# A change to a kernel

A Trainium2 kernel in Tile. Each change is traced through the code before it is run; then its result is given, and at the end why.

## The inputs

The reference program's inputs, by name, type and shape:

~~~text
L0_attn_x: float32 [2, 1024, 512]
L0_attn_wq: float32 [512, 512]
L0_attn_bq: float32 [512]
L0_attn_wk: float32 [512, 512]
L0_attn_bk: float32 [512]
L0_attn_wv: float32 [512, 512]
L0_attn_bv: float32 [512]
L0_attn_wo: float32 [512, 512]
L0_attn_bo: float32 [512]
L0_ffn_W_router: float32 [512, 8]
L0_ffn_W_gate: float32 [512, 1376]
L0_ffn_W_up: float32 [512, 1376]
L0_ffn_W_down: float32 [1376, 512]
L0_ffn_sA_gate: float32 [512, 8]
L0_ffn_sB_gate: float32 [8, 1376]
L0_ffn_sA_up: float32 [512, 8]
L0_ffn_sB_up: float32 [8, 1376]
L0_ffn_sA_down: float32 [1376, 8]
L0_ffn_sB_down: float32 [8, 512]
L0_ffn_A_gate: float32 [8, 512, 8]
L0_ffn_B_gate: float32 [8, 8, 1376]
L0_ffn_A_up: float32 [8, 512, 8]
L0_ffn_B_up: float32 [8, 8, 1376]
L0_ffn_A_down: float32 [8, 1376, 8]
L0_ffn_B_down: float32 [8, 8, 512]
L0_ffn_expert_bias: float32 [8]
~~~

## The kernel

This version passes the check below. Parts that the changes do not touch are left out, as marked.

~~~python
from contextlib import ExitStack
from itertools import cycle
import concourse.bass as bass
import concourse.tile as tile
from concourse import mybir
from concourse.bass import ts
from concourse.masks import make_identity
from concourse._compat import with_exitstack
F32 = mybir.dt.float32
AF = mybir.ActivationFunctionType
ALU = mybir.AluOpType
AX = mybir.AxisListType
P = 128
# ... lines 14 to 41 left out
):
    nc = tc.nc
    PSUM = bass.MemoryType.PSUM
# ... lines 45 to 47 left out
    NT, D = x.shape
    DFF = w_gate.shape[1]
    E = w_router.shape[1]
    LR = a_gate.shape[1]
    RANK = LR // (E + 1)
    ER = E * RANK
    SCALE = 1.0 / RANK
    DK = D // N_HEADS
    HPC = P // DK
    NC = D // P
    NTILE = NT // P
    TB = 512
    TPB = TB // P
    NBATCH = 2
    TPBATCH = NTILE // NBATCH
    BT = NT // NBATCH
    FULL = DFF // P
    NP = FULL // 2
    REST = DFF - FULL * P
    RC = slice(FULL * P, DFF)
    SG = P // 32
    HD = D // 2
    UT = TB // 2
# ... lines 71 to 76 stand in the diff
        return stack.enter_context(tc.tile_pool(name=name, bufs=bufs, reuse_waits="tile", **k))
    const = pool(ctx, "const")
    dram = ctx.enter_context(tc.tile_pool(name="dram", bufs=1, space=DRAM))
    slots = pool(ctx, "slots")
    def slot(k, shape, name):
        return slots.tile([P, *shape], F32, tag=f"s{k}", name=name)
    h_dram = [[dram.tile([2, P, 4, UT], F32, name=f"h_dram{b}_{j}") for j in range(NP)] for b in range(NBATCH)]
    r_dram = [dram.tile([2, REST, 2, UT], F32, name=f"r_dram{b}") for b in range(NBATCH)]
    q_dram = [[dram.tile([2, P, 4, UT], F32, name=f"q_dram{b}_{j}") for j in range(NPQ)] for b in range(NBATCH)]
    kvo_dram = [dram.tile([P, NC, D], F32, name=f"kvo_dram{b}") for b in range(NBATCH)]
    ffn_stack = ExitStack()
    ffn = pool(ffn_stack, "ffn")
    xnT = [[slot(2 * b + i, [2, BT], f"xnT{b}_{i}") for i in range(2)] for b in range(NBATCH)]
    def xt(b, c, cols):
        return xnT[b][c // 2][:, c % 2, cols]
    p2_stack = ExitStack()
    p2 = pool(p2_stack, "p2")
    p2w = pool(p2_stack, "p2w", bufs=2)
    p1_stack = ExitStack()
    p1 = pool(p1_stack, "p1", side="right")
    p1w = pool(p1_stack, "p1w", bufs=2, side="right")
    ident = const.tile([P, P], F32, name="ident")
# ... lines 99 to 107 stand in the diff
    nc.scalar.dma_start(out=wk_sb[:, :, D:], in_=by_chunk(w_router))
    bk_sb = p1.tile([P, D], F32, name="bk_sb")
    nc.scalar.dma_start(out=bk_sb, in_=bk.partition_broadcast(P))
    for c in range(NC):
        nc.sync.dma_start(out=wk_sb[:, c, 0:D], in_=wkT[ts(c, P), :])
# ... lines 113 to 123 stand in the diff
    with nc.allow_non_contiguous_dma("one column for each chunk"):
        nc.sync.dma_start(out=bv_sb, in_=bv.rearrange("(c p) -> p c", p=P))
    bq_sb = p2.tile([P, NC], F32, name="bq_sb")
    nc.sync.dma_start(out=bq_sb, in_=bq)
    n_sa = 2 * NC + FULL + 1
    n_sat = (n_sa + SG - 1) // SG
    sat = const.tile([P, n_sat, P], F32, name="sat")
    sa = p1.tile([P, n_sat * SG, 32], F32, name="sa")
    ones = p1.tile([P, P], F32, name="ones")
    nc.gpsimd.memset(ones, 1.0)
    ksd = []
    for b in range(NBATCH):
        t = p2.tile([P, 2, NC, 32], F32, name=f"ksd{b}")
        nc.gpsimd.memset(t, 0.0)
        ksd.append(t)
    nc.gpsimd.memset(sa, 0.0)
    agu_sb = p2.tile([P, NC, 2 * ER], F32, name="agu_sb")
    def gather_factors():
        for i in range(2):
            nc.gpsimd.tensor_copy(sa[:, i * NC : (i + 1) * NC, 0:RANK], a_in[:, :, i, ER:LR])
            nc.gpsimd.tensor_copy(agu_sb[:, :, i * ER : (i + 1) * ER], a_in[:, :, i, 0:ER])
        nc.gpsimd.tensor_copy(sa[:, 2 * NC : 2 * NC + FULL, 0:RANK], ad_sb[:, 0:FULL, ER:LR])
        nc.gpsimd.tensor_copy(sa[0:REST, 2 * NC + FULL, 0:RANK], ad_sb[0:REST, FULL, ER:LR])
    before = p2.tile([P, E, E], F32, name="before")
    nc.gpsimd.memset(before, 0.0)
    for e in range(1, E):
        nc.gpsimd.memset(before[:, e, 0:e], 1.0)
    spread = p2.tile([P, 2, P], F32, name="spread")
    def make_spread():
        for c in range(SG):
            rows = slice(c * 32, (c + 1) * 32)
            for g in range(2):
                nc.gpsimd.tensor_copy(
                    spread[rows, g, :].rearrange("p (h k) -> p h k", k=DK),
                    ident[rows, :]
# ... lines 159 to 175 stand in the diff
        for i in range(first, first + n):
            st = p1w.tile([P, nc.vector.BN_STATS_DIM], F32, tag="st", name=f"st{i}")
# ... lines 178 to 259 stand in the diff
                nc.vector.tensor_copy(
# ... lines 261 to 266 stand in the diff
            )
        def values(self):
            self.kvd = p1.tile([P, NC, P], F32, tag="kvd", name=f"kvd{self.b}")
            nc.gpsimd.memset(self.kvd, 0.0)
            pv = self.bank(f"pv{self.b}", [P, NC, P])
            for c in range(NC):
                for m in range(NC):
                    nc.tensor.matmul(
                        pv[:, c, :], wv_sb[:, m, ts(c, P)], self.gt[:, m, ts(c, P)], start=(m == 0), stop=(m == NC - 1)
                    )
            for h in range(HPC):
                rows = slice(h * DK, (h + 1) * DK)
                nc.vector.tensor_add(self.kvd[rows, :, rows], self.ksr[rows, :, rows], pv[rows, :, rows])
        def outputs(self, chunks):
            for c in chunks:
                po = self.bank(f"pko{self.b}_{c}")
                nc.tensor.matmul(po, self.kvd[:, c, :], wo_sb[:, c, :], start=True, stop=True)
                nc.scalar.copy(self.gt[:, c, :], po)
            if chunks[-1] == NC - 1:
                nc.sync.dma_start(out=kvo_dram[self.b], in_=self.gt)
    def shared_factors(i):
        pa = bank(f"psa{i}")
# ... lines 289 to 292 left out
    def route(n):
        sc = p2.tile([P, TPB, E], F32, tag="sc", name=f"sc{n}")
        nc.scalar.activation(sc, lg[n], AF.Sigmoid)
        bi = p2.tile([P, TPB, E], F32, tag="bi", name=f"bi{n}")
        nc.vector.tensor_add(bi, sc, eb_sb.unsqueeze(1).to_broadcast([P, TPB, E]))
        sh = [P, TPB, E, E]
        bj = bi.unsqueeze(2).to_broadcast(sh)
        be = bi.unsqueeze(3).to_broadcast(sh)
        gt = p2.tile(sh, F32, tag="gt", name=f"gt{n}")
        nc.vector.tensor_tensor(gt, bj, be, ALU.is_gt)
        eq = p2.tile(sh, F32, tag="eq", name=f"eq{n}")
        nc.vector.tensor_tensor(eq, bj, be, ALU.is_equal)
        nc.vector.tensor_mul(eq, eq, before.unsqueeze(1).to_broadcast(sh))
        nc.vector.tensor_add(gt, gt, eq)
        rank = p2.tile([P, TPB, E], F32, tag="rank", name=f"rank{n}")
        nc.vector.tensor_reduce(rank, gt, AX.X, ALU.add)
        ws = p2.tile([P, TPB, E], F32, name=f"ws{n}")
        nc.vector.scalar_tensor_tensor(ws, rank, TOP_K - 0.5, sc, ALU.is_lt, ALU.mult)
        sm = p2.tile([P, TPB], F32, tag="sm", name=f"sm{n}")
        nc.vector.tensor_reduce(sm, ws, AX.X, ALU.add)
        nc.vector.tensor_scalar_add(sm, sm, DIV_EPS)
        nc.vector.reciprocal(sm, sm)
        nc.vector.tensor_scalar_mul(sm, sm, SCALE)
        nc.vector.tensor_mul(ws, ws, sm.unsqueeze(2).to_broadcast([P, TPB, E]))
        return ws
    def spread_weights(n):
        wx = p2.tile([P, TPB, 2, ER], F32, tag="wx", name=f"wx{n}", bufs=2)
        for t in range(TPB):
            nc.gpsimd.tensor_copy(
                wx[:, t, :, :].rearrange("p i (e r) -> p i e r", r=RANK),
                ws[n][:, t, :].unsqueeze(1).unsqueeze(3).to_broadcast([P, 2, E, RANK]),
            )
        return wx
    def weights_across(n, wx):
        pw = bank(f"pw{n}")
        for t in range(TPB):
            nc.tensor.transpose(pw[:, ts(t, P)], wx[:, t, :, :].rearrange("p i r -> p (i r)"), ident)
# ... lines 330 to 352 stand in the diff
        t = slot(8, [4, 2, HD], "wq_sums")
        a = wq_sb.rearrange("p (k2 k) (m2 m) -> p k2 k m2 m", k=2, m=HD)
        a11, a12, a21, a22 = (a[:, k2, :, m2, :] for m2 in range(2) for k2 in range(2))
        wqs.extend((None, a11, a12, t[:, 3], a22, t[:, 0], t[:, 1], t[:, 2]))
        nc.vector.tensor_add(t[:, 0], a21, a22)
        yield
        nc.vector.tensor_sub(t[:, 1], t[:, 0], a11)
        yield
        nc.vector.tensor_sub(t[:, 2], a11, a21)
# ... lines 362 to 439 stand in the diff
        for c in range(NPQ):
            if b == 0:
                for k in (c, c + NPQ):
                    for g in range(2):
                        q[k, g] = p2w.tile([P, TB], F32, tag=f"qt{k}{g}", name=f"qt{k}{g}", bufs=1)
            else:
                t = slot(4 + c, [4, TB], f"qt1_{c}")
                for i, k in enumerate((c, c + NPQ)):
                    for g in range(2):
                        q[k, g] = t[:, 2 * i + g, :]
        qt.update({(b, k, g): v for (k, g), v in q.items()})
        two = range(NPQ)
        def product(p, banks, start=True):
            for c in two:
                for k in range(2):
                    nc.tensor.matmul(
                        banks[c], wqs[p][:, k, ts(c, P)], tsum[b][p][:, k, :], start=(start and k == 0),
                        stop=(k == 1), skip_group_check=True,
                    )
        def elu(k, g, src=None):
            v = q[k, g]
            src = v if src is None else src
            eq = p2w.tile([P, TB], F32, tag="tmp", name=f"eq{b}_{k}_{g}", bufs=3)
            nc.vector.tensor_scalar(eq, src, bq_sb[:, k : k + 1], 0.0, ALU.add, ALU.min)
            nc.scalar.activation(v, src, AF.Relu, bias=bq_sb[:, k : k + 1])
            nc.scalar.activation(eq, eq, AF.Exp)
            later(lambda: nc.vector.tensor_add(v, v, eq))
        def hook(name):
            for f in hooks.get(name, ()):
                f()
        def pair(name):
            return [bank(f"{name}{b}_{c}") for c in two]
        p2 = pair("pqx")
        product(2, p2)
        hook("P2")
        up = pair("pqu")
        product(1, up)
        for c in two:
# ... lines 478 to 496 stand in the diff
        for c in two:
            nc.vector.tensor_add(u4[c], u4[c], low[c])
        for c in two:
            elu(c + NPQ, 1)
        hook("P7")
        product(3, up, start=False)
        flush()
        for c in two:
            elu(c, 1, up[c])
        hook("P3")
        product(4, low, start=False)
        flush()
        for c in two:
            nc.vector.tensor_add(u2[c], u2[c], low[c])
        for c in two:
            elu(c + NPQ, 0)
        flush()
        hook("P4")
    pending = []
    def later(f):
        pending.append(f)
    def flush():
        while pending:
            pending.pop(0)()
    def low_rank_in(n):
        b, g = divmod(n, 2)
        cols = ts(g, TB)
# ... lines 524 to 528 left out
    def denominators(b):
# ... lines 530 to 535 left out
        den = ffn.tile([P, TB], F32, tag="den", name=f"den{b}")
# ... lines 537 to 556 left out
    def load_weights(j):
        ws = []
# ... lines 559 to 574 left out
        for i, w in enumerate((b_gate, b_up)):
            for k in range(SG):
                nc.sync.dma_start(
                    out=sb[k * 32 : k * 32 + RANK, i, :, :],
                    in_=w[ER:LR, 0 : 2 * NP * P].rearrange("r (h n) -> r h n", h=2)[:, :, ts(j, P)],
                )
        wsum[j] = (ws, sb)
    def fold_pe(j, i, tags=()):
        sb = wsum[j][1]
        pf = []
        for k in range(NC):
            rows = slice(k * 32, k * 32 + RANK)
            name = f"pf{i}_{j}_{k}"
            pf.append(spare_bank(tags[k], name) if tags else bank(name))
            nc.tensor.matmul(pf[k][:, 0 : 2 * P], sat[rows, i, :], sb[rows, i, :, :], start=True, stop=True)
        return pf
    def fold_adds(j, i, pf):
        t = wsum[j][0][i]
        v = t.rearrange("p s (k m) -> p s k m", m=P)
        for k in range(NC):
            at = v[:, k // 2 : k // 2 + 7 : 6, k % 2, :]
            nc.vector.tensor_add(at, at, pf[k][:, 0 : 2 * P].rearrange("p (h m) -> p h m", h=2))
    def fold_sums(j, i):
        t = wsum[j][0][i]
        nc.vector.tensor_add(t[:, S1, :], t[:, A21, :], t[:, A22, :])
        nc.vector.tensor_sub(t[:, S3, :], t[:, A11, :], t[:, A21, :])
# ... lines 601 to 618 stand in the diff
        shared_factors(i)
    p1_stack.close()
    tsp = pool(ctx, "tsp", side="right")
    load_weights(0)
    wx = [spread_weights(n) for n in range(2)]
    for n in range(2):
# ... lines 625 to 635 stand in the diff
            fold_sums(j, i)
        return f
    RA = P // 2
    RB = REST - RA
    def rest_cols(i):
        return slice(i * RA, (i + 1) * RA), slice(P + i * RB, P + (i + 1) * RB)
    def rest_weights():
        both = slot(7, [8, 2 * P], "w_rest").rearrange("p s n -> p (s n)")
        wide = P + 2 * RB
        t = both[:, 0 : NC * wide].rearrange("p (c n) -> p c n", n=wide)
        sb = both[:, NC * wide : (NC + 1) * wide].rearrange("p (i n) -> p i n", i=2)
        bd = both[0 : 2 * ER, (NC + 1) * wide : (NC + 2) * wide]
        nc.gpsimd.memset(bd, 0.0)
        for i, (w, bw) in enumerate(((w_gate, b_gate), (w_up, b_up))):
            rows = slice(i * ER, (i + 1) * ER)
            for at, f in zip(rest_cols(i), (slice(FULL * P, FULL * P + RA), slice(FULL * P + RA, DFF))):
                nc.sync.dma_start(out=t[:, :, at], in_=by_chunk(w)[:, :, f])
                nc.gpsimd.tensor_copy(bd[rows, at], bgu_sb[rows, f])
            for k in range(SG):
                nc.sync.dma_start(out=sb[k * 32 : k * 32 + RANK, i, :], in_=bw[ER:LR, RC])
        return t, sb, bd
    def fold_rest(i):
        t, sb, _ = w_rest
# ... lines 659 to 666 left out
    def rest(b, between=(None, None)):
        t, _, bd = w_rest
        spare = [f"qt{k}{g}" for k in range(NC) for g in range(2)]
        blk = [ts(g, TB) for g in range(2)]
        def gated_rows(ps, first, n, g, dst):
            h, v = (
                p2w.tile([P, TB], F32, tag=spare.pop(0), name=f"{n_}{b}_{g}_{dst.start}", bufs=1) for n_ in ("hr", "ur")
# ... lines 674 to 684 left out
        ps = bank(f"pr{b}_2")
# ... lines 686 to 696 left out
        for g in range(2):
            ps = bank(f"pr{b}_{g}")
# ... lines 699 to 723 left out
    TH = TB // 2
    def sums_of_four(eng, src, to):
        b11, b12 = src[:, :, 0, 0:TH], src[:, :, 0, TH:TB]
        b21, b22 = src[:, :, 1, 0:TH], src[:, :, 1, TH:TB]
# ... lines 728 to 741 left out
    def token_sums_1(eng, b):
        t = xnT[b][0][:, :, TB:BT].rearrange("p k (h n) -> p k h n", n=TH)
        b11, b21 = tsum[b][1][:, 0], tsum[b][1][:, 1]
# ... lines 745 to 750 left out
    def inner_weight_sums(eng, j, ps):
        w = [t.rearrange("p s (k m) -> p s k m", m=P) for t in wsum[j][0]]
        if ps == (3,):
            slots_ = slice(5, 6)
            to = [w[k // 2][:, A21 : A21 + 1, k % 2] for k in range(4)]
        else:
            one = ps == (2,)
            slots_ = slice(1, 2) if one else slice(0, 6, 2)
            wi = p3.tile([P, 1, 4, P], F32, tag="wi2", name=f"wi2_{j}") if one else slot(5, [4, 4, P], f"wi{j}")
            to = [wi[:, 0 : len(ps), k] for k in range(4)]
        g, u = (t[:, slots_] for t in w)
        for f in (
            lambda: eng.tensor_add(to[0], u[:, :, 0], u[:, :, 1]),
            lambda: eng.tensor_sub(to[1], to[0], g[:, :, 0]),
            lambda: eng.tensor_sub(to[2], g[:, :, 0], u[:, :, 0]),
            lambda: eng.tensor_sub(to[3], g[:, :, 1], to[1]),
        ):
            f()
            yield
        for i, p in enumerate(ps):
            WI[j, p] = {1: g[:, i, 0], 2: g[:, i, 1], 3: to[3][:, i], 4: u[:, i, 1],
                        5: to[0][:, i], 6: to[1][:, i], 7: to[2][:, i]}
    def held(name, k):
        return ps_pool[0].tile([P, TB], F32, tag=f"held{k}", name=name)
    def spare_bank(tag, name):
        return ps_pool[0].tile([P, TB], F32, tag=tag, name=name)
    class Inner:
# ... lines 778 to 783 left out
        def a(self):
            self.r = [u_tile(f"r{m}_{self.name}") for m in range(2)]
            ab, x_ = (
                ps_pool[0].tile([P, 2, TH], F32, tag=f"{t}{self.n % 2}", name=f"{t}{self.name}") for t in ("ab", "x")
# ... lines 788 to 814 left out
    def unit(j, b, hooks={}):
        ws = wsum[j][0]
# ... lines 817 to 825 left out
        def product(p, m, k, start=False):
            nc.tensor.matmul(
                pb[m], ws[m][:, A_OF[p], ts(k, P)], tsum[b][p][:, k, :], start=start, stop=True, skip_group_check=True
            )
# ... lines 830 to 841 left out
        def add(eng, to, t, v, ms=(0, 1)):
            for m in ms:
                eng.tensor_add(to[m], t[m], v[m])
        def at(name):
            for f in hooks.get(name, ()):
                f()
# ... lines 848 to 928 left out
        py = [held(f"y{m}_{tag}", m) for m in range(2)]
# ... lines 930 to 962 left out
    def fold_down(js, at, rest=False):
# ... lines 964 to 975 left out
        def sums():
            for (f, v), p in zip(to, pf):
                nc.vector.tensor_add(v, v, p[0 : v.shape[0], :])
            for j in js:
                block_diffs(wd[j])
            if rest:
                for t, w in ((wdr_diff, wdr), (bd_diff, bd_sb)):
                    nc.gpsimd.tensor_sub(t, w[:, 0:HD], w[:, HD:D])
        return products, sums
    def load_kvo(b):
        ws = []
        for j in range(NPQ):
# ... lines 988 to 996 left out
            ws.append(t)
        return ws
    def load_last():
        sb = tsp.tile([P, D], F32, name="sb_d")
        for k in range(SG):
            nc.sync.dma_start(out=sb[k * 32 : k * 32 + RANK, :], in_=b_down[ER:LR, :])
        wdr = tsp.tile([REST + 1, D], F32, name="wdr")
        nc.sync.dma_start(out=wdr[0:REST, :], in_=w_down[RC, :])
        nc.sync.dma_start(out=wdr[REST : REST + 1, :], in_=b_down[LR : LR + 1, :])
        bd = tsp.tile([2 * ER, D], F32, name="bd_sb")
        for i in range(2):
            nc.sync.dma_start(out=bd[i * ER : (i + 1) * ER, :], in_=b_down[0:ER, :])
        diffs = [tsp.tile([w.shape[0], HD], F32, name=n) for w, n in ((wdr, "wdr_diff"), (bd, "bd_diff"))]
        return sb, wdr, bd, *diffs
    sb_d, wdr, bd_sb, wdr_diff, bd_diff = load_last()
    low_rank_in(2)
    low_rank_in(3)
    denominators(1)
# ... lines 1015 to 1020 stand in the diff
    ps8.close()
    p2_stack.close()
# ... lines 1023 to 1045 stand in the diff
    def load_feature(u, i):
        at = RING[(NF * u + i) % len(RING)]
        t = (slots if at[0] == "s" else tsp).tile([P, 8, UT], F32, tag=at, name=f"f{u}_{i}")
        b, s = divmod(u, 2)
        nc.sync.dma_start(out=t[:, 0:4, :], in_=h_dram[b][i][s] if i < NP else q_dram[b][i - NP][s])
        feats[u, i] = t
# ... lines 1052 to 1058 left out
    def next_pair(j):
        pf = {}
        def pe(i):
            return lambda: pf.update({i: fold_pe(j, i, FREE[i])})
        def adds(i):
            return lambda: fold_adds(j, i, pf.pop(i))
        def sums(eng, *ps):
            return lambda: list(inner_weight_sums(eng, j, ps))
        last = {}
        def last_sums(n):
            def f():
                g = last.setdefault(0, inner_weight_sums(nc.vector, j, (1, 5, 6)))
                for _ in range(n):
                    next(g, None)
            return f
        return (
            {"6c": [pe(0)], "1d": [adds(0)], "6d": [pe(1)], "7": [adds(1)]},
            {"6c": [lambda: fold_sums(j, 0)], "2c": [lambda: fold_sums(j, 1), sums(nc.gpsimd, 3)],
             "3b": [sums(nc.gpsimd, 2), last_sums(2)], "3d": [last_sums(3)]},
        )
    for j in range(NP - 1):
# ... lines 1080 to 1087 stand in the diff
    load_down(3, "t3")
    folds = [
        fold_down((1, 3), FREE[0]), fold_down((), ("x1",), rest=True), fold_down((0, 2), FREE[0]),
        fold_down((4,), ("x0", "x1")),
    ]
    unit(NP - 1, 0, {"6c": [folds[0][0]], "1d": [folds[0][1]], "6d": [folds[1][0]], "7": [folds[1][1]]})
# ... lines 1094 to 1098 left out
    unit(NP - 1, 1, {
        "6c": [folds[2][0]], "1d": [folds[2][1]],
        "3b": [lambda: feature_sums(0, 0)], "3c": [folds[3][0]], "3d": [folds[3][1]],
        "w": [lambda: feature_sums(0, 1)], "end": [lambda: feature_sums(0, 2), flush],
# ... lines 1103 to 1105 left out
    tags = cycle(("ab0", "ab1", "x0", "x1"))
# ... lines 1107 to 1123 left out
    def load_unit(u):
# ... lines 1125 to 1129 left out
        for g in range(2):
            t = p4w.tile([P, NQ, D], F32, tag=f"xr{g}", name=f"xr{u}_{g}")
            first = b * BT + g * TB + s * UT
# ... lines 1133 to 1135 left out
    def emit_unit(u, loaded, last):
        hr, xr = loaded
        b, s = divmod(u, 2)
        ps = {
# ... lines 1140 to 1180 left out
        def tmp(name):
# ... lines 1182 to 1193 left out
        for pp in ((2, 7), (3, 4)):
            for p in pp:
                g, w, _ = left[p]
                for q in range(NQ):
                    term(p, q, hr[:, g, ts(q, P)], w)
            for q in range(NQ):
                for p in pp:
                    g, _, w = left[p]
                    rows = slice(g * ER, (g + 1) * ER)
                    term(p, q, had[rows, ts(q, P)], w[rows, :], stop=True)
        for t, d, p in ((x1, d1, 2), (x2, d2, 7), (x2, d1, 7), (x1, d2, 3), (x2, d1, 4)):
# ... lines 1205 to 1207 left out
            first = first1 if t is x1 else first2
# ... lines 1209 to 1220 left out
def _laid_out(inputs):
    import numpy as np
    a = {k: np.asarray(v) for k, v in inputs.items()}
    at = {k[len("L0_attn_"):]: v for k, v in a.items() if k.startswith("L0_attn_")}
# ... lines 1225 to 1251 left out
def kernel(**inputs):
# ... lines 1253 to 1255 left out
    shape = np.asarray(inputs["L0_attn_x"]).shape
    nc = bacc.Bacc("TRN2", target_bir_lowering=False, num_devices=1)
    arrays, args = {}, []
    for name, a in _laid_out(inputs).items():
        a = np.ascontiguousarray(a)
        arrays[f"in_{name}_dram"] = a
        args.append(nc.dram_tensor(f"in_{name}_dram", a.shape, mybir.dt.from_np(a.dtype), kind="ExternalInput").ap())
    args.append(nc.dram_tensor("out_0_dram", (shape[0] * shape[1], shape[2]), F32, kind="ExternalOutput").ap())
# ... lines 1264 to 1267 left out
~~~

## The check

Each version is built for the chip and then run in the instruction-level simulator with its race detector on. The run must end, and the outputs must be finite and agree with the reference within bounds. A version can fail by a data race, a semaphore race, a deadlock, NaN or inf, wrong values, a read of memory that it has not written, or a refusal by the build. The simulator fills memory that was never written with NaN and refuses most reads of bytes that still belong to an earlier tile. Tile gives a tile its slot at its first write; tiles of one tag take their slots in the order in which the code first writes them, while other ready work may be reordered; a deadlock over slots is found when the kernel is built.

## Change 1, to the kernel above

~~~diff
--- before.py
+++ after.py
@@ -71,6 +71,7 @@
     NQ = UT // P
     NPQ = NC // 2
     WARM = 18
+    TILES = [b * TPBATCH + g * TPB + t for b in range(NBATCH) for t in range(TPB) for g in range(2)]
     def by_chunk(w):
         return w.rearrange("(c p) n -> p c n", p=P)
     def pool(stack, name, bufs=1, **k):
@@ -99,9 +100,11 @@
     make_identity(nc, ident)
     x_sb = {}
     x_ring = slot(9, [4, D], "x_ring")
-    def load_x(i):
-        x_sb[i] = x_ring[:, i % 4, :]
-        nc.sync.dma_start(out=x_sb[i], in_=x[ts(i, P), :])
+    def hold(v):
+        nc.vector.memset(v, 0.0)
+    def load_x(n):
+        x_sb[n] = x_ring[:, n % 4, :]
+        nc.sync.dma_start(out=x_sb[n], in_=x[ts(TILES[n], P), :])
     wk_sb = p1.tile([P, NC, D + E], F32, name="wk_sb")
     load_x(0)
     load_x(1)
@@ -113,11 +116,14 @@
         if c % 2:
             load_x(2 + c // 2)
     a_in = p1.tile([P, NC, 2, LR], F32, name="a_in")
-    for i, a in enumerate((a_gate, a_up)):
-        nc.sync.dma_start(out=a_in[:, :, i, :], in_=by_chunk(a))
     ad_sb = const.tile([P, FULL + 1, LR], F32, name="ad_sb")
-    nc.sync.dma_start(out=ad_sb[:, 0:FULL, :], in_=by_chunk(a_down[0 : FULL * P, :]))
-    nc.sync.dma_start(out=ad_sb[0:REST, FULL, :], in_=a_down[RC, :])
+    def load_factors():
+        hold(a_in[:, 0, 0, 0:1])
+        for i, a in enumerate((a_gate, a_up)):
+            nc.sync.dma_start(out=a_in[:, :, i, :], in_=by_chunk(a))
+        hold(ad_sb[:, 0, 0:1])
+        nc.sync.dma_start(out=ad_sb[:, 0:FULL, :], in_=by_chunk(a_down[0 : FULL * P, :]))
+        nc.sync.dma_start(out=ad_sb[0:REST, FULL, :], in_=a_down[RC, :])
     eb_sb = p2.tile([P, E], F32, name="eb_sb")
     nc.sync.dma_start(out=eb_sb, in_=ebias.partition_broadcast(P))
     bv_sb = p1.tile([P, NC], F32, name="bv_sb")
@@ -159,17 +165,19 @@
                     .rearrange("p (c h j) -> p c h j", h=HPC, j=32 // HPC)[:, c, :, 4 * g : 4 * g + 1]
                     .to_broadcast([32, HPC, DK]),
                 )
+    idle = p1.tile([P, 2], F32, name="idle")
+    nc.gpsimd.memset(idle, 0.0)
     mv = p1.tile([P, NTILE, nc.vector.BN_AGGR_DIM], F32, name="mv")
     rstd = p1.tile([P, NTILE], F32, name="rstd")
     wT = [const.tile([P, BT], F32, name=f"wT{b}") for b in range(NBATCH)]
     psum1 = ExitStack()
     ps_kv_pool = pool(psum1, "ps_kv", space=PSUM)
-    ps_pool = [pool(psum1, "ps1", bufs=4, space=PSUM)]
+    ps_pool = [pool(psum1, "ps1", space=PSUM)]
     tags = None
-    def bank(name, shape=None):
-        tag = next(tags) if tags else "ps"
+    def bank(name, shape=None, tag=None):
+        tag = tag or (next(tags) if tags else "ps")
         return ps_pool[0].tile(shape or [P, TB], F32, tag=tag, name=name)
-    warm = bank("warm", [P, NC, P])
+    warm = bank("warm", [P, NC, P], "pt")
     for _ in range(WARM):
         nc.tensor.transpose(warm[:, 0, :], ident, ident)
     def moments(first, n):
@@ -178,82 +186,224 @@
             nc.vector.bn_stats(out=st, in_=x_sb[i])
             nc.vector.bn_aggr(out=mv[:, i, :], in_=st)
     def deviations(first, n):
+        variances(first, n)
+        reciprocals()
+    made = []
+    def variances(first, n):
         sl = slice(first, first + n)
         ve = p1w.tile([P, TPB], F32, tag="ve", name=f"ve{first}")[:, 0:n]
         nc.vector.tensor_scalar_add(ve, mv[:, sl, 1], LN_EPS)
         sd = p1w.tile([P, TPB], F32, tag="sd", name=f"sd{first}")[:, 0:n]
         nc.scalar.activation(sd, ve, AF.Sqrt)
+        if first > 2:
+            nc.scalar.activation(idle[:, 1:2], idle[:, 0:1], AF.Exp)
+        made.append((first, n, sl, ve, sd))
+    def reciprocals():
+        first, n, sl, ve, sd = made.pop(0)
         r0 = p1w.tile([P, TPB], F32, tag="r0", name=f"r0{first}")[:, 0:n]
         nc.vector.reciprocal(r0, sd)
         nt = p1w.tile([P, TPB], F32, tag="nt", name=f"nt{first}")[:, 0:n]
-        nc.vector.tensor_mul(nt, r0, r0)
-        nc.vector.tensor_mul(nt, nt, ve)
+        cols = [slice(k, k + 1) for k in range(n)]
+        for c in cols:
+            nc.vector.tensor_scalar(nt[:, c], r0[:, c], r0[:, c], ve[:, c], ALU.mult, ALU.mult)
         nc.vector.tensor_scalar(nt, nt, -0.5, 1.5, ALU.mult, ALU.add)
-        nc.vector.tensor_mul(rstd[:, sl], r0, nt)
+        for k, c in enumerate(cols):
+            nc.vector.tensor_scalar_mul(rstd[:, first + k : first + k + 1], nt[:, c], r0[:, c])
     xns = {}
-    def norm(i):
-        xns[i] = p1w.tile([P, D], F32, tag="xn", name=f"xn{i}", bufs=4)
+    def norm(n):
+        k = n % 6
+        xns[n] = (
+            p1w.tile([P, D], F32, tag=f"xn{k}", name=f"xn{n}", bufs=1)
+            if k < 4 else p2w.tile([P, D], F32, tag=f"qt{k - 2}1", name=f"xn{n}", bufs=1)
+        )
         nc.vector.tensor_scalar(
-            xns[i], x_sb[i], mv[:, i, 0:1], rstd[:, i : i + 1], ALU.subtract, ALU.mult
+            xns[n], x_sb[n], mv[:, n, 0:1], rstd[:, n : n + 1], ALU.subtract, ALU.mult
         )
-    def transpose_x(i):
-        pt = bank(f"pt{i}", [P, NC, P])
+    def transpose_x(n, tag="pt"):
+        i = TILES[n]
+        pt = bank(f"pt{i}", [P, NC, P], tag)
         for c in range(NC):
-            nc.tensor.transpose(pt[:, c, :], xns[i][:, ts(c, P)], ident)
+            nc.tensor.transpose(pt[:, c, :], xns[n][:, ts(c, P)], ident)
         for k in range(2):
             nc.scalar.copy(xnT[i // TPBATCH][k][:, :, ts(i % TPBATCH, P)], pt[:, 2 * k : 2 * k + 2, :])
+    KH = HD + E
+    wks = ffn.tile([P, 8 * KH], F32, tag="xa", name="wk_sums").rearrange("p (s k n) -> p s k n", s=4, k=2)
+    wk_of = {
+        (m, k): wk_sb[:, 2 * k : 2 * k + 2, HD:] if m == 0 else wk_sb[:, 2 * k : 2 * k + 2, 0:HD]
+        for m in range(2) for k in range(2)
+    }
+    WK = {1: wk_of[0, 0], 2: wk_of[0, 1], 3: wks[:, 3], 4: wk_of[1, 1],
+          5: wks[:, 0], 6: wks[:, 1, :, 0:HD], 7: wks[:, 2, :, 0:HD]}
+    def key_weight_sums():
+        a11, a12 = (wk_of[0, k][:, :, 0:HD] for k in range(2))
+        a21, a22 = wk_of[1, 0], wk_of[1, 1]
+        s1, s2, s3, s4 = (wks[:, k, :, 0:HD] for k in range(4))
+        nc.gpsimd.tensor_add(s1, a21, a22)
+        nc.gpsimd.tensor_sub(s2, s1, a11)
+        nc.gpsimd.tensor_sub(s3, a11, a21)
+        nc.gpsimd.tensor_sub(s4, a12, s2)
+        for k in range(2):
+            nc.gpsimd.tensor_copy(wks[:, 3 * k, :, HD:], wk_of[0, k][:, :, HD:])
     lg = {}
-    def project_k(i, between=None):
-        cols = ts(i % TPBATCH, P)
-        pk = [bank(f"pk{i}_{s}", [P, HD + s * E]) for s in range(2)]
-        for c in range(NC):
-            if c == NC - 1 and between:
-                between()
-            for s in range(2):
-                nc.tensor.matmul(
-                    pk[s], xt(i // TPBATCH, c, cols), wk_sb[:, c, s * HD : (s + 1) * HD + s * E],
-                    start=(c == 0), stop=(c == NC - 1),
-                )
-        g, t = i // TPB, i % TPB
-        if t == 0:
-            lg[g] = p2.tile([P, TPB, E], F32, tag="lg", name=f"lg{g}", bufs=2)
-        nc.scalar.copy(lg[g][:, t, :], pk[1][:, HD:])
-        kt = p1w.tile([P, D], F32, tag="kt", name=f"kt{i}", bufs=3)
-        for s in range(2):
-            nc.vector.tensor_add(kt[:, ts(s, HD)], pk[s][:, 0:HD], bk_sb[:, ts(s, HD)])
-        ek = p1w.tile([P, D], F32, tag="ek", name=f"ek{i}")
+    for g in range(NTILE // TPB):
+        lg[g] = p2.tile([P, TPB, E], F32, name=f"lg{g}")
+    def elu_min(kt, name):
+        ek = p2w.tile([P, D], F32, tag="tmp", name=name, bufs=3)
         nc.vector.tensor_scalar_min(ek, kt, 0.0)
         nc.scalar.activation(ek, ek, AF.Exp)
-        return kt, ek
+        return ek
     def elu_k(kt, ek):
         nc.vector.scalar_tensor_tensor(kt, kt, 0.0, ek, ALU.max, ALU.add)
-    def accumulate(i, pg, ksum, xn, kt):
-        j = i % TPBATCH
-        if j == 0:
-            nc.gpsimd.tensor_copy(ksum, kt)
+    def k_tile(n):
+        return p1w.tile([P, D], F32, tag="kt", name=f"kt{n}", bufs=4)
+    LO, HI = slice(0, HD), slice(HD, D)
+    def project_k(n, groups, between=None):
+        i = TILES[n]
+        cols = ts(i % TPBATCH, P)
+        kt = k_tile(n)
+        for group in groups:
+            pk = {s: bank(f"pk{n}_{s}", tag=tag)[:, 0 : HD + s * E] for s, tag in group}
+            for c in range(NC):
+                if c == NC - 1 and between:
+                    between()
+                    between = None
+                for s in pk:
+                    nc.tensor.matmul(
+                        pk[s], xt(i // TPBATCH, c, cols), wk_sb[:, c, s * HD : (s + 1) * HD + s * E],
+                        start=(c == 0), stop=(c == NC - 1),
+                    )
+            for s in pk:
+                if s == 1:
+                    nc.scalar.copy(lg[i // TPB][:, i % TPB, :], pk[s][:, HD:])
+                nc.vector.tensor_add(kt[:, ts(s, HD)], pk[s][:, 0:HD], bk_sb[:, ts(s, HD)])
+        return kt
+    TK = {}
+    def pair_token_sums(m):
+        list(pair_token_steps(m))
+    def pair_token_steps(m):
+        b, t = divmod(m, TPB)
+        ca, cb = ts(t, P), slice(TB + t * P, TB + (t + 1) * P)
+        if b == 0:
+            t12, t34 = sums0[0][:, :, :, ca], sums0[1][:, :, :, ca]
         else:
-            nc.gpsimd.tensor_add(ksum, ksum, kt)
-        for m in range(NC):
-            nc.tensor.matmul(pg[m], xn[:, ts(m, P)], kt, start=(j == 0), stop=(j == TPBATCH - 1))
+            t12, t34 = (
+                p2w.tile([P, 2, 2, P], F32, tag=f"qt{t % 2}{g}", name=f"t{'1234'[2 * g : 2 * g + 2]}_{m}", bufs=1)
+                for g in range(2)
+            )
+        b11, b12 = xnT[b][0][:, :, ca], xnT[b][0][:, :, cb]
+        b21, b22 = xnT[b][1][:, :, ca], xnT[b][1][:, :, cb]
+        nc.vector.tensor_sub(t34[:, 0], b22, b12)
+        yield
+        nc.vector.tensor_sub(t12[:, 0], b12, b11)
+        nc.vector.tensor_sub(t12[:, 1], b22, t12[:, 0])
+        nc.vector.tensor_sub(t34[:, 1], b21, t12[:, 1])
+        TK[m] = {1: b11, 2: b21, 3: b22, 4: t34[:, 1], 5: t12[:, 0], 6: t12[:, 1], 7: t34[:, 0]}
+    def accumulate(n, pg, ksum, kt, ms=range(4)):
+        j = n % TPBATCH
+        for m in ms:
+            nc.tensor.matmul(pg[m], xns[n][:, ts(m, P)], kt, start=(j == 0), stop=(j == TPBATCH - 1))
+    def add_keys(late):
+        (na, _, ksum, ka), (_, _, _, kb) = late
+        if na % TPBATCH == 0:
+            nc.gpsimd.tensor_add(ksum, ka, kb)
+        else:
+            for kt in (kb, ka):
+                nc.gpsimd.tensor_add(ksum, ksum, kt)
+    def k_pair(m, late, hooks={}):
+        b, t = divmod(m, TPB)
+        na, nb = 2 * m, 2 * m + 1
+        tk = TK[m]
+        ua, x_, lo = (bank(f"k{n}{m}", tag=n)[:, 0:w] for n, w in (("ua", KH), ("x", KH), ("lo", HD)))
+        ka, kb = k_tile(na), k_tile(nb)
+        la, lb = lg[2 * b][:, t, :], lg[2 * b + 1][:, t, :]
+        l_a, l_b = late
+        ahead = 2 * m + 2 < NTILE
+        def at(name):
+            for f in hooks.get((m, name), ()):
+                f()
+        def product(p, out, start=False):
+            w = WK[p]
+            for k in range(2):
+                nc.tensor.matmul(
+                    out[:, 0 : w.shape[-1]], tk[p][:, k, :], w[:, k, :], start=(start and k == 0), stop=(k == 1),
+                    skip_group_check=True,
+                )
+        product(2, x_, True)
+        product(7, lo, True)
+        product(1, ua, True)
+        def norms():
+            if ahead:
+                for n in range(2 * m + 2, 2 * m + 4):
+                    norm(n)
+                    load_x_if(n + 4)
+        if m == 1:
+            moments(4, 2)
+            variances(4, 2)
+        nc.vector.tensor_copy(la, ua[:, HD:])
+        nc.vector.tensor_add(ka[:, HI], ua[:, 0:HD], bk_sb[:, HI])
+        nc.vector.tensor_add(ka[:, HI], ka[:, HI], x_[:, 0:HD])
+        nc.vector.tensor_add(la, la, x_[:, HD:])
+        if m == 1:
+            reciprocals()
+        norms()
+        at("n")
+        add_keys(late)
+        if m > 1:
+            accumulate(*l_a)
+        else:
+            accumulate(*l_b, ms=range(3))
+        product(6, ua)
+        nc.vector.tensor_add(ka[:, LO], ua[:, 0:HD], bk_sb[:, LO])
+        at("a")
+        if ahead:
+            transpose_x(2 * m + 2)
+        accumulate(*l_b, ms=range(2) if m > 1 else ())
+        more = 2 * m + 4 < NTILE
+        if more:
+            moments(2 * m + 4, 2)
+            variances(2 * m + 4, 2)
+        product(5, ua)
+        nc.vector.tensor_add(kb[:, LO], ua[:, 0:HD], bk_sb[:, LO])
+        nc.vector.tensor_add(kb[:, LO], kb[:, LO], lo)
+        if ahead:
+            transpose_x(2 * m + 3)
+        accumulate(*l_b, ms=range(2, 4) if m > 1 else (3,))
+        at("b")
+        if m > 1 and ahead:
+            pair_token_sums(m + 1)
+        product(4, lo)
+        product(3, ua)
+        nc.vector.tensor_add(ka[:, LO], ka[:, LO], lo)
+        sums = pair_token_steps(2) if m == 1 else iter(())
+        next(sums, None)
+        ea = elu_min(ka, f"ek{na}") if m > 1 else None
+        nc.vector.tensor_add(kb[:, HI], ua[:, 0:HD], bk_sb[:, HI])
+        nc.vector.tensor_copy(lb, ua[:, HD:])
+        ea = ea or elu_min(ka, f"ek{na}")
+        list(sums)
+        elu_k(ka, ea)
+        eb = elu_min(kb, f"ek{nb}")
+        if more:
+            reciprocals()
+        elu_k(kb, eb)
+        return ka, kb
     class Finish:
         def __init__(self, b, pg, ksum):
             self.b, self.pg, self.ksum = b, pg, ksum
             self.made = 0
         def bank(self, name, shape=None):
             if self.b == 0:
-                return bank(name, shape)
+                return bank(name, shape, "pt" if name in ("pr0", "pko0_3") else "x")
             self.made += 1
             return ps_kv_pool.tile(shape or [P, TB], F32, tag=f"pg{(self.made - 1) % NC}", name=name)
         def copies(self):
             self.gt = slot(7, [NC, D], f"gt{self.b}")
             for m in range(NC):
                 nc.scalar.copy(self.gt[:, m, :], self.pg[m])
-        def sums(self):
+        def chunk_sums(self):
             pc = self.bank(f"pc{self.b}", [P, NC])
             for c in range(NC):
                 nc.tensor.matmul(pc[:, c : c + 1], self.ksum[:, ts(c, P)], ones[:, 0:1], start=True, stop=True)
-            pr = self.bank(f"pr{self.b}")
-            nc.tensor.matmul(pr, ones, self.ksum, start=True, stop=True)
             k = ksd[self.b]
             for h in range(HPC):
                 rows = slice(h * DK, (h + 1) * DK)
@@ -261,6 +411,9 @@
                     k[rows, 0, :, 8 * h : 8 * h + 4], pc[rows, :].unsqueeze(2).to_broadcast([DK, NC, 4])
                 )
             nc.gpsimd.tensor_copy(k[:, 1, :, 4:32], k[:, 0, :, 0:28])
+        def sums(self):
+            pr = self.bank(f"pr{self.b}")
+            nc.tensor.matmul(pr, ones, self.ksum, start=True, stop=True)
             self.ksr = p1.tile([P, NC, P], F32, tag="ksr", name=f"ksr{self.b}")
             nc.vector.tensor_mul(
                 self.ksr, bv_sb.unsqueeze(2).to_broadcast([P, NC, P]), pr.rearrange("p (c n) -> p c n", n=P)
@@ -330,23 +483,28 @@
         nc.scalar.copy(wT[n // 2][:, ts(n % 2, TB)], pw)
     tsum = []
     tsum_pair = []
+    def take_sums(b, i):
+        if not i:
+            t = slot(10 if b == 0 else 9, [2, 2, TB], f"t12_{b}")
+            tsum.append({1: xnT[b][0][:, :, 0:TB], 2: xnT[b][1][:, :, 0:TB], 3: xnT[b][1][:, :, TB:BT]})
+            tsum_pair.append(t)
+            tsum[b].update({5: t[:, 0], 6: t[:, 1]})
+        else:
+            t = slot(11, [2, 2, TB], "t34_0") if b == 0 else tsp.tile([P, 2, 2, TB], F32, tag="t2", name="t34_1")
+            tsum[b].update({7: t[:, 0], 4: t[:, 1]})
+        return t
     def token_sums(b):
         b11, b12 = xnT[b][0][:, :, 0:TB], xnT[b][0][:, :, TB:BT]
         b21, b22 = xnT[b][1][:, :, 0:TB], xnT[b][1][:, :, TB:BT]
-        ts_ = {1: b11, 2: b21, 3: b22}
-        tsum.append(ts_)
-        t12 = slot(10 if b == 0 else 9, [2, 2, TB], f"t12_{b}")
-        tsum_pair.append(t12)
-        ts_[5], ts_[6] = t12[:, 0], t12[:, 1]
-        nc.vector.tensor_sub(ts_[5], b12, b11)
+        t12, t34 = take_sums(b, 0), None
+        nc.vector.tensor_sub(t12[:, 0], b12, b11)
         yield
-        nc.vector.tensor_sub(ts_[6], b22, ts_[5])
+        nc.vector.tensor_sub(t12[:, 1], b22, t12[:, 0])
         yield
-        t34 = slot(11, [2, 2, TB], "t34_0") if b == 0 else tsp.tile([P, 2, 2, TB], F32, tag="t2", name="t34_1")
-        ts_[7], ts_[4] = t34[:, 0], t34[:, 1]
-        nc.vector.tensor_sub(ts_[7], b22, b12)
+        t34 = take_sums(b, 1)
+        nc.vector.tensor_sub(t34[:, 0], b22, b12)
         yield
-        nc.vector.tensor_sub(ts_[4], b21, ts_[6])
+        nc.vector.tensor_sub(t34[:, 1], b21, t12[:, 1])
         yield
     wqs = []
     def query_weight_sums():
@@ -362,78 +520,84 @@
         yield
         nc.vector.tensor_sub(t[:, 3], a12, t[:, 1])
         yield
-    for i in range(2):
-        moments(i, 1)
-        deviations(i, 1)
-        norm(i)
-        load_x(i + 4)
+    def statistics(n):
+        if n < NTILE:
+            moments(n, 2)
+            deviations(n, 2)
+    def load_x_if(n):
+        if n < NTILE:
+            load_x(n)
+    for n in range(2):
+        moments(n, 1)
+        deviations(n, 1)
+        norm(n)
+        load_x(n + 4)
     transpose_x(0)
-    wq_sums, sums0, sums1 = query_weight_sums(), token_sums(0), token_sums(1)
-    late = None
+    wq_sums, sums1 = query_weight_sums(), token_sums(1)
+    sums0 = [take_sums(0, i) for i in range(2)]
     fin = []
     ws = {}
-    for i in range(NTILE):
-        if i == 0:
-            wv_sb = slot(4, [NC, D], "wv_sb")
-            nc.sync.dma_start(out=wv_sb, in_=by_chunk(wvT))
-        if i == 1:
-            wo_sb = slot(5, [NC, D], "wo_sb")
-            nc.sync.dma_start(out=wo_sb, in_=by_chunk(woT))
-        if i == 2:
-            wq_sb = slot(6, [NC, D], "wq_sb")
-            nc.sync.dma_start(out=wq_sb, in_=by_chunk(wqT))
-        if 0 < i < NTILE - 1:
-            transpose_x(i + 1)
-        if i == 0:
+    def routed(n):
+        ws[n] = route(n)
+    hooks = {
+        (1, "b"): [lambda: load_weights(wq_sb, wqT)],
+        (2, "n"): [lambda: next(wq_sums), load_factors],
+        (2, "b"): [lambda: next(wq_sums), lambda: load_weights(wv_sb, wvT)],
+        (3, "n"): [lambda: next(wq_sums), lambda: next(wq_sums)],
+        (3, "b"): [lambda: load_weights(wo_sb, woT), lambda: pair_token_sums(0), gather_factors, make_spread],
+        (4, "b"): [lambda: fin.append(Finish(0, pg, ksum)), lambda: fin[0].copies()],
+        (5, "a"): [lambda: fin[0].sums(), lambda: fin[0].chunk_sums()],
+        (6, "a"): [lambda: fin[0].values()],
+        (6, "b"): [lambda: fin[0].outputs((0,))],
+        (7, "a"): [lambda: routed(0), lambda: fin[0].outputs((1,))],
+        (7, "b"): [lambda: fin[0].outputs((2, 3))],
+    }
+    def load_weights(t, w):
+        hold(t[:, 0, 0:1])
+        nc.sync.dma_start(out=t, in_=by_chunk(w))
+    late = None
+    for m in range(NTILE // 2):
+        if m == 0:
             moments(2, 1)
-            deviations(2, 1)
-        if i + 2 < NTILE:
-            norm(i + 2)
-        if i + 6 < NTILE:
-            load_x(i + 6)
-        kt, ek = project_k(i, (lambda: transpose_x(1)) if i == 0 else None)
-        if i == 0:
+            variances(2, 1)
+            reciprocals()
+            norm(2)
+            load_x(6)
             moments(3, 1)
-        more = i % 2 == 1 and i + 3 < NTILE
-        if more:
-            moments(i + 3, 2)
-        elu_k(kt, ek)
-        if more:
-            deviations(i + 3, 2)
-        if i == 0:
-            deviations(3, 1)
-        n = i // TPB - 1
-        if i % TPB == 0 and n >= 0:
-            ws[n] = route(n)
-        if i == 1:
-            gather_factors()
-            make_spread()
-        t = i - TPBATCH
-        if t == 3:
-            fin[0].outputs((0, 1))
-        if t == 4:
-            fin[0].outputs((2, 3))
-        if late is not None:
-            accumulate(*late)
-            if t == 0:
-                fin.append(Finish(0, late[1], late[2]))
-                fin[0].copies()
-            if t == 1:
-                fin[0].sums()
-            if t == 2:
-                fin[0].values()
-        if i % TPBATCH == 0:
-            pg = [ps_kv_pool.tile([P, D], F32, tag=f"pg{m}", name=f"pg{i}_{m}") for m in range(NC)]
-            ksum = p1.tile([P, D], F32, tag="ksum", name=f"ksum{i}")
-        late = (i, pg, ksum, xns.pop(i), kt)
-        if i in (5, 6, 7, 9):
-            next(wq_sums)
-        if i in (10, 11, 13, 14):
-            next(sums0)
+            ka = project_k(0, [[(0, "lo"), (1, "ua")]], lambda: transpose_x(1))
+            variances(3, 1)
+            key_weight_sums()
+            ea = elu_min(ka, "ek0")
+            reciprocals()
+            norm(3)
+            load_x(7)
+            kb = project_k(1, [[(1, "x"), (0, "pt")]])
+            transpose_x(2, "lo")
+            elu_k(ka, ea)
+            eb = elu_min(kb, "ek1")
+            transpose_x(3, "ua")
+            pair_token_sums(1)
+            elu_k(kb, eb)
+        else:
+            if m == 1:
+                wq_sb = slot(6, [NC, D], "wq_sb")
+            if m == 2:
+                wv_sb = slot(4, [NC, D], "wv_sb")
+            if m == 3:
+                wo_sb = slot(5, [NC, D], "wo_sb")
+            ka, kb = k_pair(m, late, hooks)
+        if m % TPB == 0:
+            pg = [ps_kv_pool.tile([P, D], F32, tag=f"pg{k}", name=f"pg{m}_{k}") for k in range(NC)]
+            ksum = p1.tile([P, D], F32, tag="ksum", name=f"ksum{m}")
+        late = (2 * m, pg, ksum, ka), (2 * m + 1, pg, ksum, kb)
+        if m == 0:
+            accumulate(*late[0])
+    tags = cycle(("x", "pt", "ua", "lo"))
     bgu_sb = ffn.tile([2 * ER, DFF], F32, name="bgu_sb")
     for i, w in enumerate((b_gate, b_up)):
         nc.sync.dma_start(out=bgu_sb[i * ER : (i + 1) * ER, :], in_=w[0:ER, :])
-    xa = [ffn.tile([P, BT], F32, name=f"xa{b}") for b in range(NBATCH)]
+    both = ffn.tile([P, 8 * KH], F32, tag="xa", name="xa")
+    xa = [both[:, b * BT : (b + 1) * BT] for b in range(NBATCH)]
     qt = {}
     def query_unit(b, hooks):
         q = {}
@@ -478,19 +642,19 @@
             nc.scalar.copy(q[c, 0], up[c])
         for c in two:
             nc.vector.tensor_add(q[c, 0], q[c, 0], p2[c])
-        for c in two:
-            elu(c, 0)
         hook("P1")
         product(6, up, start=False)
         u2 = [q[c + NPQ, 0] for c in two]
         for c in two:
             nc.scalar.copy(u2[c], up[c])
-        flush()
+        for c in two:
+            elu(c, 0)
         hook("P6")
         product(5, up, start=False)
         u4 = [q[c + NPQ, 1] for c in two]
         for c in two:
             nc.scalar.copy(u4[c], up[c])
+        flush()
         hook("P5")
         low = pair("pqv")
         product(7, low)
@@ -601,18 +765,22 @@
         nc.vector.tensor_sub(t[:, S2, :], t[:, S1, :], t[:, A11, :])
         nc.vector.tensor_sub(t[:, S4, :], t[:, A12, :], t[:, S2, :])
     def last_sums():
-        ws[3] = route(3)
-        accumulate(*late)
-        fin.append(Finish(1, late[1], late[2]))
+        add_keys(late)
+        for args in late:
+            accumulate(*args)
+        for n in (1, 2):
+            routed(n)
+        fin.append(Finish(1, pg, ksum))
         fin[1].copies()
     query_unit(0, {
         "P2": [last_sums],
-        "P6": [lambda: fin[1].sums()],
+        "P6": [lambda: fin[1].chunk_sums(), lambda: fin[1].sums(), lambda: routed(3)],
         "P5": [lambda: fin[1].values()],
         "P7": [lambda: next(sums1), lambda: next(sums1)],
         "P3": [lambda: fin[1].outputs((0, 1, 2, 3))],
     })
     psum1.close()
+    tags = None
     ps8 = ExitStack()
     ps_pool[0] = pool(ps8, "ps", bufs=8, space=PSUM)
     for i in range(n_sat):
@@ -625,11 +793,16 @@
         weights_across(n, wx[n])
     low_rank_in(0)
     low_rank_in(1)
+    xdiff = []
+    def token_diffs(b, tag):
+        xdiff.append(ffn.tile([P, TB], F32, tag=tag, name=f"xdiff{b}"))
+        nc.gpsimd.tensor_sub(xdiff[b], xa[b][:, 0:TB], xa[b][:, TB:BT])
     denominators(0)
     for _ in range(2):
         next(sums1)
     for n in range(2, 4):
         weights_across(n, spread_weights(n))
+    token_diffs(0, "xd")
     def fold(j, i):
         def f():
             fold_adds(j, i, fold_pe(j, i))
@@ -1015,6 +1188,7 @@
     list(token_sums_56(nc.vector, 0, slot(6, [2, 4, TH], "ti56_0")))
     rest(0, (fold(0, 0), lambda: attend(1, 0)))
     attend(1, 1)
+    token_diffs(1, "den")
     token_sums_1(nc.vector, 0)
     rest(1, (fold(0, 1), lambda: list(inner_weight_sums(nc.vector, 0, (1, 5, 6)))))
     flush()
@@ -1023,23 +1197,17 @@
     ps_pool[0] = pool(ctx, "ps", space=PSUM)
     for k in (2, 3, 0, 1):
         held(f"place{k}", k)
+    list(inner_weight_sums(nc.gpsimd, 0, (3,)))
     ph3 = ExitStack()
     up_ = pool(ph3, "u", bufs=10)
     hp = pool(ph3, "hp", bufs=3)
     p3 = pool(ph3, "p3")
     ti56_1 = p3.tile([P, 2, 4, TH], F32, name="ti56_1")
-    for p in (2, 3):
-        list(inner_weight_sums(nc.gpsimd, 0, (p,)))
+    list(inner_weight_sums(nc.gpsimd, 0, (2,)))
     list(token_sums_23(0, slot(4, [2, 4, TH], "ti23_0")))
     token_sums_1(nc.gpsimd, 1)
     list(token_sums_56(nc.gpsimd, 1, ti56_1))
     list(token_sums_23(1, slot(7, [2, 4, TH], "ti23_1")))
-    xdiff = []
-    for b in range(NBATCH):
-        xdiff.append(ffn.tile([P, TB], F32, tag="den" if b == 0 else "xd", name=f"xdiff{b}"))
-    def token_diffs():
-        for b in range(NBATCH):
-            nc.gpsimd.tensor_sub(xdiff[b], xa[b][:, 0:TB], xa[b][:, TB:BT])
     RING = ("s10", "s11", "s4", "s7", "s5", "s9", "t2", "s2", "s3")
     NF = NP + NPQ
     feats = {}
@@ -1080,8 +1248,6 @@
         if j > 0:
             load_weights(j + 1)
         first, second = next_pair(j + 1)
-        if j == 0:
-            first["2c"] = [token_diffs]
         unit(j, 0, first)
         unit(j, 1, second)
     load_down(1, 8)
~~~

### Trace

1. Hunks in order.
- `TILES`: tile order 0,4,1,5,2,6,3,7,8,12,… (assuming NT=2048, D=512: NC=4, TPB=4, TPBATCH=8, HD=256).
- `hold`, `load_x(n)`: ring `x_ring[:, n % 4]` on slot s9.
- `load_factors`: loads of `a_in`, `ad_sb` deferred to hook (2,"n").
- `idle`; pool ps1 goes to bufs=1 with tags pt, ua, x, lo.
- `variances`/`reciprocals` through the list `made`; `norm` on tags xn0..3, qt21, qt31.
- `wks` on ffn tag xa, `WK`; `lg` as four tiles; `project_k`, `pair_token_steps`, `k_pair`.
- `Finish.bank`, `chunk_sums`; `take_sums`; main loop over pairs with `hooks`; `tags = cycle(("x","pt","ua","lo"))`; `both` on tag xa.
- `query_unit`: `elu(c, 0)` and `flush` move; `last_sums`; `tags = None`.
- `token_diffs` moved to tags xd, den; `inner_weight_sums(…,(3,))` moved up.

2. PSUM. pg0..3 take four banks, and pt, ua, x, lo four more: 8 of 8. `ua` is KH=256+E fp32 columns, inside one bank.

3. Ring and statistics. Tiles 0..3 load first; `norm(n)` precedes `load_x(n + 4)` in the prologue, for 2 and 3 at m=0, and in `norms()`. At m=1 `moments(4, 2)` reads tiles 4,5 and later `moments(6, 2)` reads 6,7, all loaded. At m=5: norm 12,13, `moments(14, 2)`; m=6 norms 14,15. `made`: each `variances` meets one `reciprocals` in order; at m=1 (4,2) is popped before `norms()`, (6,2) at the end. rstd is written before every norm.

4. Are the xn slots free in time? Tag by n%6. `norm(6)` at m=2 takes xn0, whose tile 0 was accumulated at m=0. `norm(7)` takes xn1; tile 1 is `l_b` at m=1, fully issued there (range(3), then (3,)). In general pair m writes 2m+2, 2m+3, accumulates 2m-2, 2m-1, and replaces 2m-4, 2m-3, accumulated in pair m-1. qt21/qt31 hold tiles 4,5,10,11, last read at m=6, before `query_unit(0)`. kt has bufs=4: ka(m) replaces ka(m-2), read in m-1. No cycle.

5. Accumulation flags. j = n%8: tile 0 starts all pg at m=0; tile 1 adds; tile 7 stops at m=4, before hook (4,"b") runs `copies`. At that hook `pg`, `ksum` are still batch 0's, since they are rebound after `k_pair(4)` returns. At m=5 `l_a` = tile 8 starts the new pg. `add_keys`: na=0 writes ka+kb at m=1, na=8 at m=5.

6. Does the new `ksum` block? Tag ksum has bufs=1. `ksum4` is first written by `add_keys(late)` early in `k_pair(5)` on GpSimd. The readers of `ksum0`, `fin[0].sums()` and `chunk_sums()`, come at (5,"a"), later in the same pair. These matmuls need banks pt and x, free after `transpose_x(11)` and the reads of kx5. They do not depend on `ksum4`. `chunk_sums` holds a GpSimd copy of `ksd`, not a reader of ksum. The passing version had the opposite order, but the write gets its slot at release, and the matmuls that release it do not depend on `ksum4`, so no true cycle exists. `pr0` precedes `transpose_x(12)` on tag pt in code order, and needs only ksum0 and ones. The scheduler can delay the add; this is the riskiest slot wait.

7. Product algebra. With W blocks a(m,k), m=0 the HI half: ua=P1=b11·a11, x=P2=b21·a12. ka HI = P1+P2, correct for tile a (b11, b21 are its k-halves). kb HI = P1+P6+P5+P3 = b11a11 + (b22-b12+b11)(s1-a11) + (b12-b11)s1 + b22(a12-s1+a11). Terms: b22·a12; b12: -(s1-a11)+s1 = a11; b11: a11+s1-a11-s1 = 0. Correct. kb LO = P1+P6+P5+P7: b12: a11-a11+a21 = a21; b22: s1-a11+a11-a21 = a22. Correct. ka LO = P1+P6+P7+P4: b21·a22; b11: s1-a22 = a21; b22: s1-a11+a11-a21-a22 = 0; b12: -(s1-a11)-(a11-a21)+a22 = 0. Correct.

8. Router columns. `wk_of[0,k]` spans HD: to D+E, width KH. la = b11·r0 + b21·r1. lb = P1+P5+P3 on those columns (P6 is HD wide): b11r0 + (b12-b11)·`wks[:,0]` + b22·`wks[:,3]`, and the copy loop puts r0 in slot 0, r1 in slot 3. Correct. Slots 1, 2 are read only at `0:HD`, which are written. Bits: `start` sets them over KH columns at product 1, each group owns its bank, so later adds accumulate, as the Trainium skill, "PSUM — Partial Sum Buffer", states for set bits.

9. m=0 banks. lo, ua for tile 0, pt for `transpose_x(1)` in between, x and pt for tile 1, then lo, ua for transposes; each predecessor is read before reuse. lg[0][:,0] and lg[1][:,0] are written.

10. Token sums. `sums0` columns: t=1 at m=0, t=2 by the generator at m=1 (after transposes 4,5), t=3 at m=2, t=0 at (3,"b"). All 512 columns are written before `query_unit(0)`; mapping 5,6,7,4 agrees with `take_sums`. Batch 1: pair m+1 for m=3..6 gives 4..7, tags qt00/01, qt10/11 alternate; TK[m+1] replaces TK[m-1]. In `query_unit(0)` these tags are free after pair 7.

11. Hooks. `load_weights(t, w)` is redefined later as `load_weights(j)`, but the hooks fire in the main loop while the two-argument form is bound, provided the later def is the one at line 557. `next(wq_sums)` runs four times after the load at (1,"b"). `gather_factors` at (3,"b") follows `load_factors`. wv, wo are loaded before `values` (6,"a") and `outputs`. `outputs` order 0,1,(2,3); tag x for pv0, pko0_0..2 follows the last read of kx in that pair, step "n". At (7,"a") `routed(0)` reads lg[0], complete after m=3. lg[1] likewise; lg[2] after m=7, lg[3] too. ws 0..3 all set.

12. `query_unit(0)` on four single banks. pqx takes x, pt; pqu ua, lo; pqv cycles to x, pt, released after `tensor_add(q[c,0], q[c,0], p2[c])`. `fin[1]` uses pg tags: pc→pg0, pr→pg1, pv→pg2, after `copies`. `elu(c, 0)` now follows P6; its `later` add is flushed after P5's copies. tmp bufs=3: two eq pending, flushed before the next two. `route` uses no tmp. `u2` copies read up before product 5, ordered by Tile.

13. Tag xa: `both` replaces `wks`, last read at m=7; 8·KH ≥ 2048 = 2·BT. The writers of xa are left out. `token_diffs(0,"xd")` follows `low_rank_in(0), (1)`; `token_diffs(1,"den")` follows `low_rank_in(2), (3)` and both `attend(1, ·)`. Whether xa is modified in `rest`, and where den1 is last read, is left out. The (3,) sums write `w[..][:, A21]` in place and need no p3; `fold(0,1)` was issued in `rest(1)`.

14. Legality. Each VectorE add has one PSUM input; GpSimd touches SBUF only; both pointer scalars are fp32. SBUF: xn unchanged at four, kt +2 KiB, ek moved to tmp, xa near equal; the total cannot be formed. `idle` is memset before Exp.

15. Weighing. No certain fault was found. Open risks: the ksum slot wait of step 6, SBUF space, and the unseen den and xa lines. The riskiest new access is `nc.gpsimd.tensor_add(ksum, ka, kb)` at m=5, closed by the matmuls of `fin[0].sums()` and `chunk_sums()`, which do not depend on `ksum4` and need free pt and x banks. The forecast is a pass.

Verdict before the run: it passes the check (chance of passing: 72 in 100).

### Result

The version passed the check. It also gave the right result on a Trainium2 chip.

## Why change 1 passed

A near version produced NaN or inf:

~~~text
NonfiniteError: dt.float32@idle_148_set:[[1, 128], [1, 1]]_acted has 128 nonfinite elements, 100%
~~~

From that version to this one:

~~~diff
--- before.py
+++ after.py
@@ -166,5 +166,5 @@
                     .to_broadcast([32, HPC, DK]),
                 )
-    idle = p1.tile([P, 1], F32, name="idle")
+    idle = p1.tile([P, 2], F32, name="idle")
     nc.gpsimd.memset(idle, 0.0)
     mv = p1.tile([P, NTILE, nc.vector.BN_AGGR_DIM], F32, name="mv")
@@ -197,5 +197,5 @@
         nc.scalar.activation(sd, ve, AF.Sqrt)
         if first > 2:
-            nc.scalar.activation(idle, idle, AF.Exp)
+            nc.scalar.activation(idle[:, 1:2], idle[:, 0:1], AF.Exp)
         made.append((first, n, sl, ve, sd))
     def reciprocals():
~~~

The run of the near version pins one fragile place: the dummy activation in `variances`, which runs under `if first > 2`. `variances` is called with `first` = 0, 1, 2, 3, 4, 6, 8, 10, 12, 14, so the `Exp` runs seven times.

The near version wrote `nc.scalar.activation(idle, idle, AF.Exp)`, in place, so each call fed on the one before. From the memset 0.0 the values are 1, 2.718, 15.15, about 3.8e6, and the fifth call overflows fp32 to inf on every partition. The message matches: `idle_148_set`, one column, "128 nonfinite elements, 100%".

This version makes `idle` `[P, 2]` and writes `nc.scalar.activation(idle[:, 1:2], idle[:, 0:1], AF.Exp)`. Column 0 is written only by `nc.gpsimd.memset(idle, 0.0)`, so every call computes exp(0) = 1 into column 1, and nothing accumulates.

The rule comes from the message: a nonfinite result of an activation fails the run even in a tile that feeds no output. No other printed line reads `idle`, so the inf of the near version would likely leave the outputs on a chip unchanged; not run.

The trace in hindsight. The steps on product algebra, router columns and slot order (4 to 10) carried the forecast, and they hold on recount, except one sentence of step 6. "The passing version had the opposite order" is false: there `accumulate(*late)` at `i` = 9 first wrote the new `ksum` with `nc.gpsimd.tensor_copy(ksum, kt)`, and `fin[0].sums()` under `if t == 1` came after it. The order was the same as here, so the slot wait was not new.

Step 14 closed `idle` with "`idle` is memset before Exp". That is true but does not close the risk, since the near version has the same memset; the separate input and output columns close it.

Step 15 named the `ksum` write as the riskiest access; the pass settles it, with SBUF space and the `den` and `xa` doubts of step 13. Step 1 guessed NT and D, step 6 rested on the scheduler's reordering, and steps 11 and 13 rested on left-out lines.

To carry over. When a change adds a dummy activation that is issued repeatedly, check whether its output is its own input and iterate the values over the real number of calls; an initial memset protects only the first call.
